# A change to a kernel

A Trainium2 kernel in raw Bass. Each change is traced through the code before it is run; then its result is given, and at the end why.

## The inputs

The reference program's inputs, by name, type and shape:

~~~text
x: float32 [8192, 64]
adj: float32 [8192, 8192]
L0_gnn_u: float32 [8192, 64]
L1_gnn_W: float32 [128, 64]
L1_gnn_b: float32 [64]
L2_gnn_W: float32 [64, 64]
L3_gnn_W: float32 [64, 128]
~~~

## The kernel

This version passes the check below.

~~~python
from contextlib import ExitStack
import concourse.bass as bass
from concourse import mybir
N = 8192
F = 64
P = 128
TILES = N // P
BLOCK_TILES = 8
BLOCKS = TILES // BLOCK_TILES
COLS = BLOCK_TILES * P
BANK = 512
BANKS = COLS // BANK
FEATS = BLOCK_TILES * F
CHUNK_TILES = 2
CHUNKS = 30
RING = 6
LOADS = CHUNKS // RING
CACHED = TILES - CHUNKS * CHUNK_TILES - 1
MIDDLE = CHUNKS // 2
SOURCE_BLOCKS = (2, 3, 1, 4, 5, 6, 0, 7)
SOURCES = [B * BLOCK_TILES + t for B in SOURCE_BLOCKS for t in range(BLOCK_TILES)]
APART = slice(2 * BLOCK_TILES - 1 - CACHED, 2 * BLOCK_TILES)
SINGLE, *KEPT = SOURCES[APART]
del SOURCES[APART]
BLOCK_AT = {next(i for i, J in enumerate(SOURCES) if J // BLOCK_TILES == B) // CHUNK_TILES: rank
            for rank, B in enumerate(SOURCE_BLOCKS)}
FIRST_ORDER = list(range(CHUNKS))
LATER_ORDER = [(n + RING) % CHUNKS for n in range(CHUNKS)]
BOTH_SUMMED = 14
SUMMED_TILES = ([(0, 1) if c < BOTH_SUMMED else (0,) for c in range(CHUNKS)],
                [() if c < BOTH_SUMMED else (1,) for c in range(CHUNKS)])
LAYERS = 4
P_DROP = 0.1
LN_EPS = 1e-5
L2_EPS = 1e-12
LEAST_DEGREE = 2.0 ** -100
HAS_SELF = (False, True, True, False)
HAS_TOP = (False, True, False, True)
SUMS_DEGREE = (True, True, False, False)
FIRST_STEPS, PROLOGUE_STEPS, EPILOGUE_STEPS = 2, 8, (8, 19, 8, 3)
EPILOGUE_ROOTS = (1, 2, 1, 0)
PROLOGUE_AT = {0: (0, 1), 3: (2,), 6: (3,), 10: (4,), 14: (5,), 18: (6,), 22: (7,)}
def place_of(layer, n):
    return n if layer % 2 == 0 else n * -1 + (BLOCKS - 1)
def tops_before(layer):
    return BLOCKS * sum(HAS_TOP[:layer])
def chunk_uses(layer, n, use):
    return layer * (BLOCKS * LOADS - 1) + 1 + n * LOADS + use
def gnn_stack(nc, x_in, stream_in, single_in, cached_in, u_in, w1_in, b1_in, w2_in, w3_in, x_out):
    fp32 = mybir.dt.float32
    ALU = mybir.AluOpType
    ACT = mybir.ActivationFunctionType
    X = mybir.AxisListType.X
    ctx = ExitStack()
    with ctx:
        def sbuf(name, shape):
            return ctx.enter_context(nc.sbuf_tensor(name, shape, fp32))
        def psum(name, shape):
            return ctx.enter_context(nc.psum_tensor(name, shape, fp32))
        def sem(name):
            return ctx.enter_context(nc.semaphore(name))
        x = sbuf("x", [P, TILES * F])
        h = [sbuf(f"h{i}", [P, TILES * F]) for i in range(2)]
        u = h[1]
        ring = [sbuf(f"ring{i}", [P, CHUNK_TILES * COLS]) for i in range(RING)]
        single = sbuf("single", [P, COLS])
        cache = sbuf("cache", [P, BLOCKS * CACHED * COLS])
        y_sb = sbuf("y_sb", [P, COLS])
        own_h = sbuf("own_h", [P, FEATS])
        own_hT = sbuf("own_hT", [P, COLS])
        row_sum = sbuf("row_sum", [P, COLS])
        ident = sbuf("ident", [P, P])
        ones = sbuf("ones", [P, 1])
        below = sbuf("below", [P, LAYERS, F])
        above = sbuf("above", [P, LAYERS, F])
        squares, z_sb = row_sum[:, 0:FEATS], row_sum[:, FEATS:2 * FEATS]
        early_squares, early_z = y_sb[:, 0:FEATS], y_sb[:, FEATS:2 * FEATS]
        mean = sbuf("mean", [P, BLOCK_TILES])
        to_root = sbuf("to_root", [P, 2 * BLOCK_TILES])
        rooted = sbuf("rooted", [P, 2 * BLOCK_TILES])
        inverse = sbuf("inverse", [P, 2 * BLOCK_TILES])
        inv_deg = sbuf("inv_deg", [P, BLOCK_TILES])
        degree = sbuf("degree", [P, TILES])
        deg_rsqrt = sbuf("deg_rsqrt", [P, TILES])
        Y = psum("Y", [P, COLS])
        HT = psum("HT", [P, COLS])
        Z = psum("Z", [P, FEATS])
        TOP = psum("TOP", [P, FEATS])
        DEG = psum("DEG", [P, BANK])
        x_loaded = [sem(f"x_loaded{i}") for i in range(4)]
        weights_loaded = sem("weights_loaded")
        weights_clear = sem("weights_clear")
        consts_ready = sem("consts_ready")
        chunk_loaded = [sem(f"chunk_loaded{i}") for i in range(RING)]
        single_loaded = sem("single_loaded")
        cache_loaded = sem("cache_loaded")
        chunk_multiplied = sem("chunk_multiplied")
        chunk_summed = sem("chunk_summed")
        half_summed = sem("half_summed")
        single_multiplied = sem("single_multiplied")
        rest_summed = sem("rest_summed")
        h_blocks = sem("h_blocks")
        own_h_ready = sem("own_h_ready")
        hT_done = sem("hT_done")
        hT_copied = sem("hT_copied")
        first_bank_done = sem("first_bank_done")
        y_copied = sem("y_copied")
        z_done = sem("z_done")
        root_asked = sem("root_asked")
        root_done = sem("root_done")
        dve_step = sem("dve_step")
        gp_step = sem("gp_step")
        out_stored = sem("out_stored")
        block = ctx.enter_context(nc.Block())
        def own(buf, b):
            return buf[:, bass.ds(b * FEATS, FEATS)]
        def by_tile(ap):
            return ap.rearrange("p (t f) -> p t f", f=F)
        def spread(ap):
            return ap.unsqueeze(2).to_broadcast([P, BLOCK_TILES, F])
        @block.sync
        def _(sp):
            def load_block(layer, n, b, first):
                blocks = layer * BLOCKS + n
                order = FIRST_ORDER if first else LATER_ORDER
                if first and 0 < layer <= 2:
                    sp.wait_ge(chunk_summed, layer * BLOCKS * CHUNKS + RING)
                    sp.wait_ge(rest_summed, 2 * layer * BLOCKS + 1)
                for i, c in enumerate(order):
                    if i == MIDDLE and not (first and layer > 0):
                        sp.wait_ge(single_multiplied, blocks + 1)
                        if layer == 0:
                            sp.wait_ge(rest_summed, 2 * n + 1)
                        sp.dma_start(single[:, :], single_in[b]).then_inc(single_loaded, 16)
                        if layer == 0:
                            sp.dma_start(cache[:, bass.ds(b * CACHED * COLS, CACHED * COLS)],
                                         cached_in[b]).then_inc(cache_loaded, 16)
                    if first and layer > 0 and i < RING:
                        continue
                    sp.wait_ge(chunk_multiplied, blocks * CHUNKS + i + 1)
                    if SUMS_DEGREE[layer] and (i < RING or SUMMED_TILES[layer][order[i - RING]]):
                        sp.wait_ge(chunk_summed, blocks * CHUNKS + i + 1)
                    sp.dma_start(ring[c % RING][:, :], stream_in[b, LATER_ORDER.index(c)]).then_inc(chunk_loaded[c % RING], 16)
            for layer in range(LAYERS):
                load_block(layer, 0, place_of(layer, 0), True)
                with sp.Fori(1, BLOCKS) as n:
                    load_block(layer, n, sp.snap(place_of(layer, n)), False)
        @block.gpsimd
        def _(gp):
            nc.gpsimd.memset(above[:, :, :], 0.0).then_inc(weights_clear, 1)
            nc.gpsimd.memset(ident[:, :], 0.0)
            nc.gpsimd.memset(ones[:, :], 1.0)
            nc.gpsimd.memset(below[:, 0, :], 0.0).then_inc(gp_step, 1)
            gp.wait_ge(gp_step, 1)
            nc.gpsimd.affine_select(out=ident[:, :], in_=ident[:, :], compare_op=ALU.not_equal, fill=1.0,
                                    base=0, pattern=[[-1, P]], channel_multiplier=1)
            nc.gpsimd.affine_select(out=below[:, 0, :], in_=below[:, 0, :], compare_op=ALU.not_equal,
                                    fill=1.0, base=0, pattern=[[-1, F]],
                                    channel_multiplier=1).then_inc(gp_step, 1)
            gp.wait_ge(gp_step, 2)
            nc.gpsimd.affine_select(out=below[:, 0, :], in_=below[:, 0, :], compare_op=ALU.not_equal,
                                    fill=1.0, base=-F, pattern=[[-1, F]],
                                    channel_multiplier=1).then_inc(consts_ready, 1)
            for layer in range(1, LAYERS):
                gp.wait_ge(h_blocks, (layer + 1) * BLOCKS)
                with gp.Fori(0, BLOCKS) as n:
                    b = gp.snap(place_of(layer, n))
                    gp.wait_ge(chunk_multiplied, (layer * BLOCKS + n) * CHUNKS + RING)
                    nc.gpsimd.tensor_copy(own_h[:, :], own(h[layer % 2], b)).then_inc(own_h_ready, 1)
                    if layer == LAYERS - 1:
                        gp.wait_ge(h_blocks, (layer + 1) * BLOCKS + n + 1)
                        gp.dma_start(x_out[:, bass.ds(b * FEATS, FEATS)], own(x, b)).then_inc(out_stored, 16)
            gp.wait_ge(out_stored, 16 * BLOCKS)
        @block.scalar
        def _(act):
            quarter = TILES * F // 4
            for q in (1, 0, 2, 3):
                part = slice(q * quarter, (q + 1) * quarter)
                act.dma_start(x[:, part], x_in[:, part]).then_inc(x_loaded[q], 16)
                act.dma_start(u[:, part], u_in[:, part]).then_inc(x_loaded[q], 16)
            act.wait_ge(weights_clear, 1)
            act.dma_start(above[0:F, 1, :], w1_in[0:F, :]).then_inc(weights_loaded, 16)
            act.dma_start(above[F:F + 1, 1, :], b1_in).then_inc(weights_loaded, 16)
            act.dma_start(above[0:F, 3, :], w3_in[0:F, :]).then_inc(weights_loaded, 16)
            for half in (slice(0, F), slice(F, 2 * F)):
                act.dma_start(below[half, 1, :], w1_in[F:2 * F, :]).then_inc(weights_loaded, 16)
                act.dma_start(below[half, 2, :], w2_in).then_inc(weights_loaded, 16)
                act.dma_start(below[half, 3, :], w3_in[F:2 * F, :]).then_inc(weights_loaded, 16)
            def root(number):
                act.wait_ge(root_asked, number)
                nc.scalar.activation(rooted[:, :], to_root[:, :], ACT.Sqrt).then_inc(root_done, 1)
            with act.Fori(0, BLOCKS) as n:
                root(n + 1)
            roots = BLOCKS
            for layer in range(LAYERS):
                with act.Fori(0, BLOCKS) as b:
                    if HAS_TOP[layer]:
                        act.wait_ge(hT_done, tops_before(layer) + b + 1)
                        for k in range(BANKS):
                            cols = slice(k * BANK, (k + 1) * BANK)
                            nc.scalar.copy(own_hT[0:F, cols], HT[0:F, cols]).then_inc(hT_copied, 1)
                    for k in range(BANKS):
                        if k < BANKS - 1:
                            act.wait_ge(first_bank_done, layer * BLOCKS + b + 1)
                        else:
                            act.wait_ge(chunk_multiplied, (layer * BLOCKS + b + 1) * CHUNKS + RING)
                        cols = slice(k * BANK, (k + 1) * BANK)
                        nc.scalar.copy(y_sb[:, cols], Y[:, cols]).then_inc(y_copied, 1)
                    for r in range(EPILOGUE_ROOTS[layer]):
                        root(roots + b * EPILOGUE_ROOTS[layer] + r + 1)
                roots += BLOCKS * EPILOGUE_ROOTS[layer]
        @block.tensor
        def _(pe):
            def multiply(h_now, tiles, first, last, place):
                done = []
                for k in range(BANKS):
                    for J, cols, half in tiles:
                        mm = nc.tensor.matmul(
                            Y[half * F:(half + 1) * F, k * BANK:(k + 1) * BANK],
                            h_now[:, J * F:(J + 1) * F], place(cols, k), start=first, stop=last)
                    done.append(mm)
                return done
            def fixed(buf, k):
                return buf[:, k * BANK:(k + 1) * BANK]
            def own_part(layer, n):
                pe.wait_ge(own_h_ready, (layer - 1) * BLOCKS + n + 1)
                for t in range(BLOCK_TILES):
                    cols = slice(t * P, (t + 1) * P)
                    if HAS_SELF[layer]:
                        nc.tensor.matmul(Y[0:F, cols], own_h[:, t * F:(t + 1) * F], ident[:, :],
                                         start=False, stop=False)
                if HAS_TOP[layer]:
                    for t in range(BLOCK_TILES):
                        cols = slice(t * P, (t + 1) * P)
                        mm = nc.tensor.matmul(HT[0:F, cols], own_h[:, t * F:(t + 1) * F], ident[:, :],
                                              start=True, stop=True)
                    mm.then_inc(hT_done, 1)
            def finish(layer, n):
                blocks = layer * BLOCKS + n
                pe.wait_ge(h_blocks, blocks + BLOCKS)
                if SUMS_DEGREE[layer]:
                    pe.wait_ge(chunk_summed, (blocks + 1) * CHUNKS + RING)
                    for t in range(BLOCK_TILES):
                        nc.tensor.matmul(DEG[:, t:t + 1], row_sum[:, t * P:(t + 1) * P], ones[:, :],
                                         start=True, stop=True)
                if HAS_TOP[layer]:
                    pe.wait_ge(hT_copied, (tops_before(layer) + n + 1) * BANKS)
                    for t in range(BLOCK_TILES):
                        nc.tensor.matmul(TOP[:, t * F:(t + 1) * F], own_hT[:, t * P:(t + 1) * P],
                                         above[:, layer, :], start=True, stop=True)
                pe.wait_ge(y_copied, (blocks + 1) * BANKS)
                for t in range(BLOCK_TILES):
                    mm = nc.tensor.matmul(Z[:, t * F:(t + 1) * F], y_sb[:, t * P:(t + 1) * P],
                                          below[:, layer, :], start=True, stop=True)
                mm.then_inc(z_done, 1)
            def one_block(layer, n, b, first):
                h_now = h[layer % 2]
                blocks = layer * BLOCKS + n
                if not (first and layer == 0):
                    pe.wait_ge(y_copied, blocks * BANKS)
                if first and layer > 0:
                    pe.wait_ge(h_blocks, (layer + 1) * BLOCKS - 1)
                for i, c in enumerate(FIRST_ORDER if first else LATER_ORDER):
                    rank = BLOCK_AT.get(c)
                    if first and layer == 0 and rank is not None:
                        pe.wait_ge(h_blocks, rank + 1)
                    elif first and rank == BLOCKS - 2:
                        pe.wait_ge(h_blocks, (layer + 1) * BLOCKS)
                    if i == 1 and not first:
                        finish(layer, n - 1)
                    elif i == 1 and layer > 0:
                        finish(layer - 1, BLOCKS - 1)
                    if i == MIDDLE:
                        pe.wait_ge(single_loaded, (layer * (BLOCKS - 1) + n + 1) * 16)
                        multiply(h_now, [(SINGLE, single, 1)], False, False,
                                 fixed)[-1].then_inc(single_multiplied, 1)
                        if layer == 0:
                            pe.wait_ge(cache_loaded, (n + 1) * 16)
                        for m, J in enumerate(KEPT):
                            def kept(_, k):
                                return cache[:, bass.ds((b * CACHED + m) * COLS + k * BANK, BANK)]
                            multiply(h_now, [(J, cache, 0)], False, False, kept)
                        if HAS_SELF[layer] or HAS_TOP[layer]:
                            own_part(layer, n)
                    pe.wait_ge(chunk_loaded[c % RING], chunk_uses(layer, n, i // RING) * 16)
                    buf = ring[c % RING]
                    tiles = [(SOURCES[c * CHUNK_TILES + k], buf[:, k * COLS:(k + 1) * COLS], k)
                             for k in range(CHUNK_TILES)]
                    done = multiply(h_now, tiles, i == 0, i == CHUNKS - 1, fixed)
                    done[-1].then_inc(chunk_multiplied, 1)
                done[0].then_inc(first_bank_done, 1)
            pe.wait_ge(consts_ready, 2)
            for layer in range(LAYERS):
                if layer == 1:
                    pe.wait_ge(weights_loaded, 9 * 16)
                one_block(layer, 0, place_of(layer, 0), True)
                with pe.Fori(1, BLOCKS) as n:
                    one_block(layer, n, pe.snap(place_of(layer, n)), False)
            finish(LAYERS - 1, BLOCKS - 1)
        @block.vector
        def _(dve):
            nc.vector.memset(mean[:, 0:1], 0.0).then_inc(chunk_multiplied, RING)
            nc.vector.memset(mean[:, 1:2], 0.0).then_inc(chunk_summed, RING)
            nc.vector.memset(mean[:, 2:3], 0.0).then_inc(single_multiplied, 1)
            nc.vector.memset(mean[:, 3:4], 0.0).then_inc(rest_summed, 1)
            nc.vector.memset(to_root[:, :], 1.0).then_inc(dve_step, 1)
            nc.vector.memset(own_hT[:, :], 0.0).then_inc(dve_step, 1)
            dve.wait_ge(dve_step, FIRST_STEPS)
            nc.vector.memset(own_hT[F:F + 1, :], 1.0).then_inc(consts_ready, 1)
            class Chain:
                def __init__(self, before):
                    self.before, self.steps = before, 0
                def __call__(self, instruction):
                    self.steps += 1
                    instruction.then_inc(dve_step, 1)
                    dve.wait_ge(dve_step, self.before + self.steps)
            def ask_roots(chain, roots):
                dve.wait_ge(root_done, roots)
            def add(chain, out, a, c):
                chain(nc.vector.tensor_tensor(out, a, c, ALU.add))
            def copy(chain, out, a):
                chain(nc.vector.tensor_scalar(out, a, 1.0, None, ALU.mult))
            def new_state(chain, xs, z):
                add(chain, z_sb, z, xs)
                copy(chain, xs, z_sb)
            def layer_norm(chain, hs, roots, scale=None, last=None, scratch=(z_sb, squares)):
                z, sq = scratch
                c3, s3 = by_tile(z), by_tile(sq)
                first = slice(0, BLOCK_TILES)
                chain(nc.vector.tensor_reduce(mean[:, :], c3, X, ALU.add))
                chain(nc.vector.scalar_tensor_tensor(out=c3, in0=spread(mean[:, :]), scalar=-1.0 / F, in1=c3,
                                                     op0=ALU.mult, op1=ALU.add))
                chain(nc.vector.tensor_tensor(sq, z, z, ALU.mult))
                chain(nc.vector.tensor_reduce(inverse[:, first], s3, X, ALU.add))
                nc.vector.tensor_scalar(to_root[:, first], inverse[:, first], 1.0 / F, LN_EPS, ALU.mult,
                                        ALU.add).then_inc(root_asked, 1)
                dve.wait_ge(root_done, roots)
                chain(nc.vector.reciprocal(inverse[:, first], rooted[:, first]))
                if scale is not None:
                    chain(scale(inverse[:, first]))
                done = nc.vector.scalar_tensor_tensor(out=by_tile(hs), in0=c3, scalar=0.0,
                                                      in1=spread(inverse[:, first]), op0=ALU.max, op1=ALU.mult)
                if last is None:
                    done.then_inc(h_blocks, 1)
                else:
                    chain(done)
                    last().then_inc(h_blocks, 1)
            def block_ended(count):
                dve.wait_ge(h_blocks, count)
            def prologue(n, chain):
                b = SOURCE_BLOCKS[n]
                dve.wait_ge(x_loaded[b // 2], 32)
                chain(nc.vector.tensor_copy(early_z, own(x, b)))
                layer_norm(chain, own(h[0], b), n + 1, scratch=(early_z, early_squares),
                           scale=lambda r: nc.vector.tensor_scalar(r, r, 1.0 / (1.0 - P_DROP), None, ALU.mult),
                           last=lambda: nc.vector.scalar_tensor_tensor(
                               out=own(h[0], b), in0=own(u, b), scalar=P_DROP, in1=own(h[0], b),
                               op0=ALU.is_ge, op1=ALU.mult))
                block_ended(n + 1)
            def sum_chunk(layer, n, i, c, before, after, halves, behind_rest):
                start = (layer * BLOCKS + n) * CHUNKS + RING
                dve.wait_ge(chunk_loaded[c % RING], chunk_uses(layer, n, i // RING) * 16)
                tiles = [ring[c % RING][:, k * COLS:(k + 1) * COLS] for k in SUMMED_TILES[layer][c]]
                if before == 0:
                    step = (nc.vector.tensor_tensor(row_sum[:, :], tiles[0], tiles[1], ALU.add)
                            if len(tiles) == 2 else nc.vector.tensor_copy(row_sum[:, :], tiles[0]))
                else:
                    if behind_rest:
                        dve.wait_ge(rest_summed, 2 * (layer * BLOCKS + n) + 3)
                    else:
                        dve.wait_ge(chunk_summed, start + before)
                    step = nc.vector.tensor_tensor(row_sum[:, :], row_sum[:, :], tiles[0], ALU.add)
                    if len(tiles) == 2:
                        step.then_inc(half_summed, 1)
                        dve.wait_ge(half_summed, n * (BOTH_SUMMED - 1) + halves + 1)
                        step = nc.vector.tensor_tensor(row_sum[:, :], row_sum[:, :], tiles[1], ALU.add)
                step.then_inc(chunk_summed, after - before)
            def sum_rest(layer, n, b, before):
                blocks = layer * BLOCKS + n
                dve.wait_ge(chunk_summed, blocks * CHUNKS + RING + before)
                if layer == 0:
                    dve.wait_ge(single_loaded, (n + 1) * 16)
                    dve.wait_ge(cache_loaded, (n + 1) * 16)
                kept = [cache[:, bass.ds((b * CACHED + m) * COLS, COLS)] for m in range(CACHED)]
                for m, tile in enumerate([single[:, :], kept[0]] if layer == 0 else kept[1:]):
                    if m:
                        dve.wait_ge(rest_summed, 2 * blocks + m + 1)
                    nc.vector.tensor_tensor(row_sum[:, :], row_sum[:, :], tile, ALU.add).then_inc(rest_summed, 1)
            def sum_tiles(layer, n, b, first):
                order = FIRST_ORDER if first else LATER_ORDER
                last = max(i for i, c in enumerate(order) if SUMMED_TILES[layer][c])
                before = halves = 0
                behind_rest = False
                for i, c in enumerate(order):
                    if i == MIDDLE:
                        sum_rest(layer, n, b, before)
                        behind_rest = True
                    if layer == 0 and first and i in PROLOGUE_AT:
                        for k in PROLOGUE_AT[i]:
                            prologue(k, Chain(FIRST_STEPS + k * PROLOGUE_STEPS))
                    if SUMMED_TILES[layer][c]:
                        after = CHUNKS if i == last else i + 1
                        sum_chunk(layer, n, i, c, before, after, halves, behind_rest)
                        behind_rest = False
                        halves += before > 0 and len(SUMMED_TILES[layer][c]) == 2
                        before = after
                dve.wait_ge(chunk_summed, (layer * BLOCKS + n + 1) * CHUNKS + RING)
            def epilogue(layer, n, b, chain, roots):
                blocks = layer * BLOCKS + n
                xs, hs = own(x, b), own(h[(layer + 1) % 2], b)
                z, z3, Z3, s3 = z_sb, by_tile(z_sb), by_tile(Z[:, :]), by_tile(squares)
                deg, rsq = (a[:, bass.ds(b * BLOCK_TILES, BLOCK_TILES)] for a in (degree, deg_rsqrt))
                lo, hi = slice(0, BLOCK_TILES), slice(BLOCK_TILES, 2 * BLOCK_TILES)
                dve.wait_ge(z_done, blocks + 1)
                if layer == 0:
                    copy(chain, deg, DEG[:, lo])
                    new_state(chain, xs, Z[:, :])
                    layer_norm(chain, hs, roots + 1)
                elif layer == 1:
                    chain(nc.vector.scalar_tensor_tensor(out=deg, in0=DEG[:, lo], scalar=1.0, in1=deg,
                                                         op0=ALU.add, op1=ALU.add))
                    chain(nc.vector.tensor_scalar(inv_deg[:, :], deg, 1.0, None, ALU.max))
                    chain(nc.vector.reciprocal(inv_deg[:, :], inv_deg[:, :]))
                    chain(nc.vector.tensor_tensor(z3, Z3, spread(inv_deg[:, :]), ALU.mult))
                    add(chain, z, TOP[:, :], z)
                    chain(nc.vector.scalar_tensor_tensor(out=squares, in0=z, scalar=0.0, in1=z,
                                                         op0=ALU.max, op1=ALU.mult))
                    chain(nc.vector.tensor_reduce(mean[:, :], s3, X, ALU.add))
                    chain(nc.vector.tensor_scalar(to_root[:, lo], mean[:, :], L2_EPS ** 2, None, ALU.max))
                    nc.vector.tensor_scalar(to_root[:, hi], deg, LEAST_DEGREE, None,
                                            ALU.max).then_inc(root_asked, 1)
                    dve.wait_ge(root_done, roots + 1)
                    chain(nc.vector.reciprocal(inverse[:, :], rooted[:, :]))
                    chain(nc.vector.scalar_tensor_tensor(out=rsq, in0=deg, scalar=0.0, in1=inverse[:, hi],
                                                         op0=ALU.is_gt, op1=ALU.mult))
                    chain(nc.vector.scalar_tensor_tensor(out=z3, in0=z3, scalar=0.0,
                                                         in1=spread(inverse[:, lo]), op0=ALU.max, op1=ALU.mult))
                    new_state(chain, xs, z)
                    layer_norm(chain, hs, roots + 2,
                               scale=lambda r: nc.vector.tensor_tensor(r, r, rsq, ALU.mult))
                elif layer == 2:
                    chain(nc.vector.tensor_tensor(z3, Z3, spread(rsq), ALU.mult))
                    new_state(chain, xs, z)
                    layer_norm(chain, hs, roots + 1)
                else:
                    chain(nc.vector.reciprocal(inv_deg[:, :], deg))
                    chain(nc.vector.tensor_tensor(z3, Z3, spread(inv_deg[:, :]), ALU.mult))
                    add(chain, z, TOP[:, :], z)
                    nc.vector.tensor_tensor(xs, z, xs, ALU.add).then_inc(h_blocks, 1)
            def one_block(layer, n, b, first, steps, roots):
                if SUMS_DEGREE[layer]:
                    sum_tiles(layer, n, b, first)
                chain = Chain(steps + n * EPILOGUE_STEPS[layer])
                epilogue(layer, n, b, chain, roots + n * EPILOGUE_ROOTS[layer])
                block_ended((layer + 1) * BLOCKS + n + 1)
                assert chain.steps == EPILOGUE_STEPS[layer], (layer, chain.steps)
            steps, roots = FIRST_STEPS + BLOCKS * PROLOGUE_STEPS, BLOCKS
            for layer in range(LAYERS):
                one_block(layer, 0, place_of(layer, 0), True, steps, roots)
                with dve.Fori(1, BLOCKS) as n:
                    one_block(layer, n, dve.snap(place_of(layer, n)), False, steps, roots)
                steps += BLOCKS * EPILOGUE_STEPS[layer]
                roots += BLOCKS * EPILOGUE_ROOTS[layer]
def kernel(x, adj, L0_gnn_u, L1_gnn_W, L1_gnn_b, L2_gnn_W, L3_gnn_W):
    import numpy as np
    import concourse.bacc as bacc
    from concourse.bass_utils import run_bass_kernel_spmd
    a = np.asarray(adj).reshape(P, BLOCKS, BLOCK_TILES, P, TILES).transpose(1, 4, 3, 2, 0)
    stream = a[:, SOURCES].reshape(BLOCKS, CHUNKS, CHUNK_TILES, P, COLS).transpose(0, 1, 3, 2, 4)
    stream = stream[:, LATER_ORDER]
    cached = a[:, KEPT].reshape(BLOCKS, CACHED, P, COLS).transpose(0, 2, 1, 3)
    arrays = {
        "x_in": np.asarray(x).reshape(P, TILES * F),
        "stream_in": stream.reshape(BLOCKS, CHUNKS, P, CHUNK_TILES * COLS),
        "single_in": a[:, SINGLE].reshape(BLOCKS, P, COLS),
        "cached_in": cached.reshape(BLOCKS, P, CACHED * COLS),
        "u_in": np.asarray(L0_gnn_u).reshape(P, TILES * F),
        "w1_in": np.asarray(L1_gnn_W),
        "b1_in": np.asarray(L1_gnn_b).reshape(1, F),
        "w2_in": np.asarray(L2_gnn_W),
        "w3_in": np.asarray(L3_gnn_W).T,
    }
    arrays = {name: np.ascontiguousarray(v) for name, v in arrays.items()}
    nc = bacc.Bacc("TRN2", target_bir_lowering=False, num_devices=1, dynamic_dma_scratch_size=2048)
    args = [nc.dram_tensor(name, v.shape, mybir.dt.from_np(v.dtype), kind="ExternalInput").ap()
            for name, v in arrays.items()]
    out = nc.dram_tensor("x_out", (P, TILES * F), mybir.dt.float32, kind="ExternalOutput").ap()
    gnn_stack(nc, *args, out)
    got = run_bass_kernel_spmd(nc, [arrays], core_ids=[0])
    return got.results[0]["x_out"].reshape(N, F)
~~~

## The check

Each version is built for the chip and then run in the instruction-level simulator with its race detector on. The run must end, and the outputs must be finite and agree with the reference within bounds. A version can fail by a data race, a semaphore race, a deadlock, NaN or inf, wrong values, a read of memory that it has not written, or a refusal by the build. The simulator fills memory that was never written with NaN and refuses most reads of bytes that still belong to an earlier tile.

## Change 1, to the kernel above

~~~diff
--- before.py
+++ after.py
@@ -268,7 +268,7 @@
                         pe.wait_ge(h_blocks, (layer + 1) * BLOCKS)
                     if i == 1 and not first:
                         finish(layer, n - 1)
-                    elif i == 1 and layer > 0:
+                    elif i == 4 and layer > 0:
                         finish(layer - 1, BLOCKS - 1)
                     if i == MIDDLE:
                         pe.wait_ge(single_loaded, (layer * (BLOCKS - 1) + n + 1) * 16)
~~~

### Trace

1. The diff has one hunk, in `one_block` on the tensor queue: `elif i == 1 and layer > 0:` becomes `elif i == 4 and layer > 0:`. The guarded call `finish(layer - 1, BLOCKS - 1)` reads `row_sum`, `own_hT` and `y_sb`, writes PSUM `DEG`, `TOP` and `Z`, and increments `z_done`. No shape, buffer or load changes.

2. First trip, layer 1, n = 0, first = True. Does the later call deadlock? `pe.wait_ge(h_blocks, (layer + 1) * BLOCKS - 1)` asks 15, the seven earlier epilogues of layer 0. Chunks 0 to 3 wait on ring slots 0 to 3 at `chunk_uses(1, 0, 0)` = 40 loads, and layer 0 made 8 × 5 = 40. So they run without the vector engine. At i = 4, `finish(0, 7)` waits for h_blocks 15, chunk_summed 8 × 30 + 6 = 246 and y_copied 16, all reachable before epilogue(0, 7). It raises `z_done` to 8, which that epilogue awaits. No cycle here.

3. Does the first block read a new state too early? Four tiles of source block 3 are removed, so rank 6 begins at index 44, chunk 22. There `pe.wait_ge(h_blocks, (layer + 1) * BLOCKS)` asks 16, well after i = 4. `own_part` stands at i = 15, also after. `y_sb` is rewritten only after `first_bank_done`, which comes from chunk 29, behind the moved `Z` matmuls in program order. The move itself is sound for n = 0.

4. Which blocks now take the branch? The chain is `if i == 1 and not first: finish(layer, n - 1)` followed by the `elif`. With the old test, i == 1 reached the `elif` only when `first` was True, since the first arm took every other block. With i == 4 the first arm is false for every block, and the new condition does not contain `first`. So a later block, with layer > 0, takes both: `finish(layer, n - 1)` at i = 1 and `finish(layer - 1, 7)` at i = 4. This body is inside `with pe.Fori(1, BLOCKS) as n`, so the extra call runs on all seven trips of layers 1, 2 and 3.

5. Trip n = 1 of layer 1, by hand. At i = 1, `finish(1, 0)` writes `DEG`, `TOP` and `Z`, and `mm.then_inc(z_done, 1)` makes 9. The vector engine passes `dve.wait_ge(z_done, blocks + 1)` with blocks = 8, and epilogue(1, 0) begins: it reads `DEG[:, lo]`, then `Z3`, then `TOP`, and writes `z` and `squares`, which are columns of `row_sum`.

6. At i = 4 the stray `finish(0, 7)` runs. Does any of its waits hold it behind that epilogue? It asks h_blocks ≥ 15, already passed; chunk_summed ≥ 246, passed; y_copied ≥ 16, passed. Layer 0 has no top, so `hT_copied` is not asked. The chunks 1 to 3 of the block wait only on `chunk_loaded`. The wait that would order it, h_blocks 17 from epilogue(1, 0), is in `finish(1, 1)` of the next trip. Nothing closes this.

7. So the tensor engine writes `DEG` and `Z` while the vector engine may read them, in the same bank and quadrants; the Trainium skill's PSUM page says two engines there at once are a collision the hardware does not arbitrate. It also reads all of `row_sum` while the epilogue writes `z_sb` and `squares` there. These are unordered pairs whatever the timing.

8. The count is wrong as well: the stray call makes `z_done` 10, so epilogue(1, 1), which asks 10, can start before `finish(1, 1)` at block n = 2. A middle trip, n = 4, adds another stray increment, and by n = 7 the count is seven ahead. Values would then be wrong too: `Z` is made again with `below[:, 0, :]` in place of layer 1's weights.

9. Does the extra call stall anything? All its waits are met by old counts, and extra increments only release waiters early. The build has no new operand or space: the same matmuls on the same tensors. `z_done` is incremented by one in-order engine, so no second incrementer arises.

10. Weighing: the fault met first is in layer 1, n = 1, the stray `DEG`, `Z` and `row_sum` accesses against epilogue(1, 0), with no wait between them on any schedule. Wrong values come only after it. The forecast is a data race.

Verdict before the run: it fails with a data race (chance of passing: 3 in 100).

### Result

The version failed with a data race.

~~~text
PsumBankConflict: PSUM bank conflict (core 0): PE WRITE(DEG) and the earlier DVE READ(DEG) both use PSUM bank 6, partitions 0-31, and nothing orders them: the earlier instruction is DVE instruction #546 and engine PE is only synchronized with DVE instructions through #545.
Prior Instruction I-4255 : DVE TensorScalarPtr wait:S[z_done]>=9 out=[dt.float32@degree_set+56:[[64, 128], [1, 8]]] in=[dt.float32@DEG_set:[[512, 128], [1, 8]], 1, dt.float32@degree_set+56:[[64, 128], [1, 8]]] op0=AluOpType.add reverse0=False op1=AluOpType.add reverse1=False apply_transpose=False is_tensor_scalar_addr=False is_scalar_tensor_tensor=True is_tensor_tensor_scan=False negate_second_output=False  update:S[dve_step]++1
Current Instruction I-2348 :  PE Matmult wait:S[chunk_summed]>=246 out=[dt.float32@DEG_set:[[512, 128], [1, 1]]] in=[dt.float32@ones_set:[[1, 128], [1, 1]], dt.float32@row_sum_set:[[1024, 128], [1, 128]]] start_tensor_calc=True stop_tensor_calc=True tile_size=(128, 128) tile_position=(0, 0) 
~~~

## Trying a fix

Step 4 found the lost exclusion of later blocks, and steps 5 to 7 the pair reported: DVE #546 reads DEG after z_done>=9, while PE's stray finish(0, 7), held only by old counts already met such as chunk_summed>=246, writes DEG in PSUM bank 6. The moved branch has to test first explicitly.

~~~diff
--- before.py
+++ after.py
@@ -269,5 +269,5 @@
                     if i == 1 and not first:
                         finish(layer, n - 1)
-                    elif i == 4 and layer > 0:
+                    elif i == 4 and first and layer > 0:
                         finish(layer - 1, BLOCKS - 1)
                     if i == MIDDLE:
~~~

With first tested, each block is finished once, so z_done again reaches blocks + 1 only for its own block. The moved call remains at i = 4 for the first block of layers 1 to 3. Chunks 0 to 3 there use slots already loaded, the block-entry y_copied wait protects Y, and sync waits for the old sums before refilling slots. The last state is awaited at chunk 22. No hidden deadlock is apparent; the remaining risk is an overlooked ordering. Chance of passing: 95 in 100.

The patched version passed the check.

The pass confirms the cure: `first` removes the stray calls and adds no waits, and the move to i = 4 stays. It gives nothing up, and no other place needs mending. One forecast phrase is too wide: "sync waits for the old sums" holds for layers 1 and 2 (`0 < layer <= 2`); layer 3 has no such wait and needs none, since layer 2 sums nothing. The patched version was not run on a chip.

## Why change 1 failed

An `elif` inherits the exclusions of the arm before it only for the values that arm takes. While both arms tested i == 1, `not first` in the first arm kept later blocks out of the second; at i = 4 it excludes nothing. A chip is exposed as well: the PSUM page of the Trainium skill describes same-bank, same-quadrant access by two engines as an error, and the early `z_done` release does not depend on such an overlap.

The trace in hindsight. The forecast was right. Step 4 decided it, by seeing that the first arm no longer shields later blocks; steps 5 and 6 then found the exact pair. Steps 4 to 6 hold. The failing run settles the `DEG` conflict only; the `Z` and `row_sum` overlaps and the early `z_done` release of steps 7 and 8 rest on the code. The patched version has none of them, and its pass bears out steps 2 and 3: the move to i = 4 is sound for the first block.

To carry over. When the test in one arm of an `if`/`elif` chain changes, work out what the earlier arm excluded for the old value, and list which loop trips now reach the later arm. If the call it guards waits on fixed counts from an earlier layer, check whether those waits are already met on the added trips; where they are, they do not order the call against the work of the current layer.
